# A change to a kernel

A Trainium2 kernel in raw Bass. Each change is traced through the code before it is run; then its result is given, and at the end why.

## The inputs

From the reference program:

~~~python
kernel_name = 'mk_flamingo_gated_d2_seqx_r8_944c7f'
~~~

The reference program's inputs, by name, type and shape:

~~~text
x: float32 [4, 256, 256]
ctx_2048: float32 [4, 256, 256]
mask_BxS2_ik0: int32 [4, 256]
g_xattn: float32 [2]
g_ffn: float32 [2]
L0_xattn_Wq: float32 [256, 256]
L0_xattn_bq: float32 [256]
L0_xattn_Wk: float32 [256, 256]
L0_xattn_bk: float32 [256]
L0_xattn_Wv: float32 [256, 256]
L0_xattn_bv: float32 [256]
L0_xattn_Wo: float32 [256, 256]
L0_xattn_bo: float32 [256]
L0_xattn_ln_gamma: float32 [256]
L0_xattn_ln_beta: float32 [256]
L0_xattn_residual_scale: float32 []
L0_ffn_W1: float32 [7, 256, 256]
L0_ffn_Wg: float32 [7, 256, 256]
L0_ffn_W2: float32 [7, 256, 256]
L0_ffn_Ws1: float32 [256, 256]
L0_ffn_Wsg: float32 [256, 256]
L0_ffn_Ws2: float32 [256, 256]
L0_ffn_gate_w: float32 [256, 7]
L0_ffn_gate_b: float32 [7]
L0_ffn_biases: float32 [7]
L1_xattn_Wi: float32 [768, 16]
L1_xattn_bi: float32 [16]
L1_xattn_Wf: float32 [768, 16]
L1_xattn_bf: float32 [16]
L1_xattn_ln_scale: float32 [256]
L1_ffn_w_gate: float32 [1024, 256]
L1_ffn_w_up: float32 [1024, 256]
L1_ffn_w_down: float32 [256, 1024]
~~~

## The kernel

This version passes the check below. Parts that the changes do not touch are left out, as marked.

~~~python
from contextlib import ExitStack
import numpy as np
import concourse.bass as bass
from concourse import mybir
P = 128
F32, F32R, BF16, U32, I32, F8 = (mybir.dt.float32, mybir.dt.float32r, mybir.dt.bfloat16, mybir.dt.uint32, mybir.dt.int32,
                                 mybir.dt.float8e4)
ALU = mybir.AluOpType
ACT = mybir.ActivationFunctionType
AX = mybir.AxisListType
K_TERM = (0, 0, 0, 1, 1, 1, 2, 2)
Q_TERM = (0, 1, 2, 0, 1, 2, 0, 1)
# ... lines 13 to 28 left out
PROJECT_BANK = (4, 5, 6, 7, 4, 5, 4, 5)
# ... lines 30 to 54 left out
def step_order(NX):
    st = lambda name, *ix: [(name, i) for i in (ix or (0,))]
    plan = st("key_masks") + st("ln_in", 0) + st("ln_root", 0) + st("turn", 0, 1, 2) + st("bias_turn") + st("project", 0) + st("turn", 3)
    plan += st("ln_out", 0) + st("project", 2) + st("turn", 4, 5) + st("mask_turn") + st("project", 1)
    def attention(g, first=0):
# ... lines 60 to 67 left out
        return [st("score", 4 * g + j) + st("clamp", 4 * g + j) + late[j] for j in range(4)]
    def attention_end(g):
        w = g // 2
        return [st("turn1", g - 1) + st("values", g), st("normalise", g - 1) + st("values_copy", g),
                st("turn2", g - 1) + st("turn2_copy", g - 1) + st("turn1", g), st("normalise", g) + st("wo", w - 1),
                st("turn2", g) + st("turn2_copy", g), st("wo", w)]
    first = attention(0)
    plan += flat(first[:2]) + st("project", 3) + st("turn", 6, 7) + st("ln_in", 1) + st("ln_root", 1) + flat(first[2:]) + st("v_project", 0)
    plan += st("ln_out", 1) + flat(attention(1)) + st("v_project", 1) + st("tanh")
    plan += weave(attention(2), st("turn", 8, 9)) + weave(attention(3), st("turn", 10, 11))
    end = attention_end(3)
    plan += end[0] + end[1] + st("project", 4) + end[2] + st("project", 5) + end[3] + end[4] + st("project", 6) + end[5]
    plan += st("delta_in", 0) + st("delta_root", 0) + st("project", 7) + st("v_project", 2, 3) + st("score", 16, 17)
    plan += st("delta_mid", 0) + st("delta_out", 0) + st("score", 18, 19) + st("ln_in", 2) + st("score", 20, 21) + st("ln_root", 2)
    plan += st("ln_out", 2) + st("score", 22, 23) + st("clamp", 16, 17, 18, 19) + st("xt", 0) + st("route", 0) + st("x_split", 0)
    rest = [st("values", 4) + st("clamp", 20, 21) + st("values_copy", 4) + st("route_rank", 0), st("clamp", 22, 23) + st("route_weigh", 0)]
    def expert(k, mx=None):
        now = st("gate", 2 * k) + st("up", 2 * k)
        if SPLIT_FROM < k + 1 < 2 * NX:
            now += st("w_split", k + 1)
        if k:
            now += st("out", 2 * k - 2)
        if mx is not None and mx < 12:
            now += st("mx_quantise", mx)
        now += st("gate", 2 * k + 1)
        if mx is not None and mx < 12:
            now += st("mx_grids", mx)
# ... lines 95 to 101 left out
    plan += st("w_split", 3)
    chain = st("delta_in", 1) + st("delta_root", 1) + st("delta_mid", 1) + st("delta_out", 1) + st("ln_in", 3) + st("ln_root", 3) + st("ln_out", 3)
    plan += weave(expert(3, 0) + expert(4, 1) + expert(5, 2), chain)
    plan += weave(expert(6, 3), st("xt", 1) + st("route", 1)) + st("x_split", 1) + weave(expert(7, 4), st("route_rank", 1) + st("route_weigh", 1))
    def cells(g, first=0):
        units = []
        for j in range(4):
            w = 4 * g + j
# ... lines 110 to 117 stand in the diff
                if j == 3:
                    u = st("turn3", g - 1) + u + st("cell_normalise", g - 1)
            if g % 4 == 0:
                u = [[], st("turn_gates", g // 4), st("spread", g // 4), st("state", g // 2)][j] + u
            if g % 4 == 1 and j == 2:
                u = st("state", g // 2 + 1) + u
# ... lines 124 to 127 left out
    def prepare(n):
        return st("ln_in", 4 + n) + st("ln_root", 4 + n) + st("ln_out", 4 + n) + st("xt", 2 + n) + st("q_high", 2 * n, 2 * n + 1) \
            + st("gate_rows", n) + st("q_split", 2 * n) + st("gate_scan", n) + st("q_split", 2 * n + 1) + st("gate_split", n) \
            + st("gate_decay", n) + st("gate_place", n)
    def finish(n):
        return st("cell_in", n) + st("cell_mid", n) + st("cell_out", n) + st("ln_in", 6 + n) + st("ln_root", 6 + n) + st("ln_out", 6 + n)
# ... lines 134 to 137 left out
    plan += st("out", 30, 31) + st("quantise", 0) + st("accumulate", 30, 31)
    line = [(1, 0), (2, 1), (3, 2), (4, None), (5, 3), (6, 4), (7, 5), (8, 6), (9, 7)]
    def stage_d(j):
# ... lines 141 to 149 left out
        return [now("last", 4, True) + early, part(0), part(1) + late, now("quantise", 0) + now("down", 3, True)]
# ... lines 151 to 157 left out
def flamingo_layers(nc, a, out):
    B, S, D = a["x"].shape
    NT = B * S // P
    KC = D // P
    H = 16
    HD = D // H
    HC = H // KC
    NE = a["L0_ffn_W1"].shape[0]
    TOP = 3
    NI = a["L1_ffn_w_gate"].shape[0]
    HALF = 512
# ... lines 169 to 172 left out
    with ExitStack() as ctx_:
# ... lines 174 to 187 left out
        hid_x = sb("hid_x", [P, HALF])
# ... lines 189 to 217 left out
        identb = sb("identb", [P, P], BF16)
        tri = sb("tri", [P, P], BF16)
# ... lines 220 to 234 left out
        tg = sb("tg", [P, 4])
# ... lines 236 to 245 left out
        st = sb("st", [P, NT, 6])
# ... lines 247 to 255 left out
        cw = sb("cw", [P, NT, NE + 1])
        gtmp = sb("gtmp", [P, 6, S])
        npart = pvs[:, :, :].rearrange("p a t -> p (a t)").bitcast(BF16)[:, 0:6 * S].rearrange("p (q t) -> p q t", q=3)
        kdecay = cmp_[:, :, :, :, :].rearrange("p a t e f -> p (a t e f)")[:, 0:D]
# ... lines 260 to 272 left out
        NQ = NT + NH
# ... lines 274 to 279 left out
        dexp_slot = lambda w: dexp[:, w % 2, :] if w < 16 or w % 4 < 2 else silu_sb[:, w % 2, :]
        probs_r = sb_rounded("probs_r", [P, 2, HC, 2 * S], "probs")
        tok_r = sb_rounded("tok_r", [P, NT, D], "tok")
        parts_r = sb_rounded("parts_r", [P, KC, HALF], "parts")
        xnT_r = sb_rounded("xnT_r", [P, KC, NT * P], "xnT")
        wexp_r = sb_rounded("wexp_r", [P, WR, 3, KC, D], "wexp")
        w_high = [probs_r[:, q, :, 384:512] for q in range(2)]
        x_high = [tok_r[:, TH * n:TH * n + TH, :].rearrange("p i d -> p (i d)").rearrange("p (c t) -> p c t", c=KC)
                  for n in range(2)]
# ... lines 289 to 295 stand in the diff
            turned evacuated projected kmask_made key_rows0 key_rows1 query_rows0 query_rows1 v_projected v_placed
            normed xt_turned xt_evacuated ck_stored cq_stored
            scores_done exp_done clamp_done pv_done pv_copied t1_done ctx_normed t2_done t2_copied
            wo_done wo_biased
            logits_done logits_read rexp_in rexp_out a_done b_done w_high_ready w_low_ready x_high_ready x_low_ready sigmoid_done silu_ready h_ready o_done x2_acc
# ... lines 301 to 307 stand in the diff
        names += [f"{n}_loaded{i}" for n in ("wg", "w2") for i in range(WR)]
        names += [f"{n}_stacked{u}" for n in "kq" for u in range(4)]
        s = {n: sem(n) for n in names}
        block = ctx_.enter_context(nc.Block())
        tiles = lambda ap: ap.rearrange("b s d -> (b s) d").rearrange("(i p) d -> p i d", p=P)
        rows = lambda ap: ap.rearrange("(c p) d -> p c d", p=P)
        x_dram, ctx_dram, out_dram = tiles(a["x"]), tiles(a["ctx_2048"]), tiles(out)
# ... lines 315 to 341 left out
        project_order = [i for name, i in plan if name == "project"]
# ... lines 343 to 347 left out
        def _(sp):
            load_ctx = lambda n: sp.dma_start(ctx[:, 4 * n:4 * n + 4, :], ctx_dram[:, 4 * n:4 * n + 4, :]).then_inc(s[f"ctx_loaded{n}"], 16)
# ... lines 350 to 353 left out
            sp.dma_start(bv[:, :], a["L0_xattn_bv"].partition_broadcast(P)).then_inc(s["bv_loaded"], 16)
            for dst, src in small_loads[:3]:
                sp.dma_start(dst, src, allow_slow_non_contiguous=True).then_inc(s["small_loaded"], 16)
            for dst, src in small_loads[3:]:
                sp.dma_start(dst, src, allow_slow_non_contiguous=True).then_inc(s["late_loaded"], 16)
            sp.dma_start(gw[:, :, :], rows(a["L0_ffn_gate_w"])).then_inc(s["router_loaded"], 16)
            def load_expert(k, which):
                e = k % (NE + 1)
                for j in which:
                    src = a["L0_ffn_Ws" + "1g2"[j]] if e == 0 else a["L0_ffn_W" + "1g2"[j]][e - 1]
                    signal = s[f"w2_loaded{k % WR}" if j == 2 else f"wg_loaded{k % WR}"]
                    sp.dma_start(wexp[:, k % WR, j, :, :], rows(src)).then_inc(signal, 16)
            def load_mx(i):
# ... lines 367 to 372 left out
                sp.dma_start(dst, src).then_inc(s[f"mx_loaded{i % 2}"], 16)
# ... lines 374 to 377 left out
            def up(w):
                k = w // 2
                if w % 2 == 1 and k + WR < NK:
                    sp.wait_ge(s["b_done"], w + 1)
                    load_expert(k + WR, (0, 1))
            def out(o):
                k = o // 2
                if o % 2 == 1 and k + WR < NK:
                    sp.wait_ge(s["o_done"], o + 1)
                    load_expert(k + WR, (2,))
            def mx_quantise(i):
                if i + 2 < NMX:
                    sp.wait_ge(s["mx_quant"], i + 1)
                    load_mx(i + 2)
            def q_split(u):
                sp.wait_ge(s[f"q_split{u % 2}"], u // 2 + 1)
                store_parts(sp, 0, u, "cq_stored", u + 1)
                if u >= 2:
                    sp.wait_ge(s["qk_done"], 8 * (u - 1))
                stack_load(sp, qrep, u % 2, 0, u, Q_TERM, s[f"q_stacked{u}"])
            def ln_in(k):
                if k == 4:
                    sp.wait_ge(s["ck_stored"], 16 * 4)
                    sp.wait_ge(s["scores_done"], 32)
                    for u in range(2):
                        stack_load(sp, krep, u, 1, u, K_TERM, s[f"k_stacked{u}"])
            def cell_values(g):
                if g in (1, 3):
                    sp.wait_ge(s["qk_done"], 4 * (g + 1))
                    u = (g + 3) // 2
                    stack_load(sp, krep, u % 2, 1, u, K_TERM, s[f"k_stacked{u}"])
            def last(i):
                sp.wait_ge(s["x_final"], i + 1)
                sp.dma_start(out_dram[:, i, :], x[:, i, :]).then_inc(s["out_stored"], 16)
            first_experts()
            steps = dict(up=up, out=out, mx_quantise=mx_quantise, q_split=q_split, ln_in=ln_in,
                         cell_values=cell_values, last=last)
            for name, i in plan:
                if name in steps:
                    steps[name](i)
            sp.wait_ge(s["out_stored"], 16 * NT)
        @block.gpsimd
        def _(gp):
# ... lines 421 to 423 left out
            gp.affine_select(out=identf[:, :], in_=identf[:, :], compare_op=ALU.not_equal, fill=1.0, base=0,
                             pattern=[[-1, P]], channel_multiplier=1).then_inc(s["idf_made"], 1)
            gp.wait_ge(s["idf_made"], 1)
            gp.tensor_copy(identb[:, :], identf[:, :]).then_inc(s["idb_made"], 1)
            for j, bb in enumerate(("bk", "bq")):
# ... lines 429 to 434 left out
            blocks = lambda ap: ap.unsqueeze(2).broadcast_to([P, ap.shape[1], 32])
            def mx_quantise(i):
                y, grid = mxraw[:, i % 2, :], mx_grid[:, i % 2, :]
                gp.wait_ge(s["mx_scaled"], i + 1)
# ... lines 439 to 445 left out
            def quantise(k):
                if k == NQ - 1:
                    return
                gp.wait_ge(s["q_rounded"], k + 1)
                if k >= 2:
                    gp.wait_ge(s["q_turned"], k - 1)
                gp.tensor_tensor(b3(q_out[:, k % 2, :]), b3(q8[:, k % 2, :]), blocks(bl[:, k % 2, 3, :]),
                                 ALU.mult).then_inc(s["q_ready"], 1)
# ... lines 454 to 456 left out
            gp.tensor_scalar(lng[:, :], lng[:, :], tg[:, 0:1], 1.0, ALU.mult, ALU.mult).then_inc(s["gscaled"], 1)
            gp.tensor_scalar(lsc[:, :], lsc[:, :], tg[:, 1:2], 1.0, ALU.mult, ALU.mult).then_inc(s["gscaled"], 1)
            seq.wait(k)
            gp.wait_ge(s["normed"], NT)
# ... lines 461 to 466 left out
            seq.add(gp.affine_select(out=tri[:, :], in_=tri[:, :], compare_op=ALU.is_ge, fill=FAR, base=0,
                                     pattern=[[1, P]], channel_multiplier=-1))
            m = seq.add(gp.memset(later[:, :, :], 1.0))
            seq.wait(m)
            gp.affine_select(out=later[:, :, :], in_=later[:, :, :], compare_op=ALU.is_gt, fill=0.0, base=0,
                             pattern=[[1, NE], [-1, NE]], channel_multiplier=0).then_inc(s["later_made"], 1)
            seq.add(gp.memset(sel[:, :, :], 0.0))
            gp.wait_ge(s["x_beta"], NT)
            seq.add(gp.memset(head_rows, 0.0))
            seq.wait()
            for q in range(3):
                for sign in range(2):
                    row = sel[32 * q:32 * q + 32, sign, :]
                    seq.add(gp.affine_select(out=row, in_=row, compare_op=ALU.not_equal, fill=1.0 - 2.0 * sign, base=0,
                                             pattern=[[-1, H]], channel_multiplier=1))
            for b in range(B):
                for c in range(KC):
                    row = head_rows[32 * b:32 * b + 32, c, :].rearrange("p (h d) -> p h d", d=HD)
                    seq.add(gp.affine_select(out=row, in_=row, compare_op=ALU.not_equal, fill=1.0, base=-HC * c,
                                             pattern=[[-1, HC], [0, HD]], channel_multiplier=1))
# ... lines 487 to 490 left out
            for j, nm in enumerate(("Wi", "Wf")):
                for r in range(3):
                    gp.dma_start(wgi[:, r, :, j, :], a["L1_xattn_" + nm][r * D:(r + 1) * D, :].rearrange("(c p) h -> p c h", p=P)).then_inc(s["gate_loaded"], 16)
# ... lines 494 to 507 left out
            def x_split(n):
# ... lines 509 to 524 left out
            seq.add(gp.affine_select(out=own, in_=own, compare_op=ALU.is_ge, fill=0.0, base=0,
                                     pattern=[[0, KC], [-HD, HC]], channel_multiplier=1))
            seq.wait()
            seq.add(gp.affine_select(out=own, in_=own, compare_op=ALU.is_ge, fill=0.0, base=HD - 1,
                                     pattern=[[0, KC], [HD, HC]], channel_multiplier=-1))
# ... lines 530 to 535 left out
            for i in range(NT):
                gp.tensor_scalar(vaug[:, i, 0:H * VS].rearrange("p (h v) -> p h v", v=VS)[:, :, 0:HD],
                                 ctx[:, i, :].rearrange("p (h v) -> p h v", v=HD), 1.0, 1.0, ALU.mult, ALU.mult).then_inc(s["ctx_v_placed"], 1)
            def w_split(k):
# ... lines 540 to 543 left out
            def q_split(u):
# ... lines 545 to 553 left out
            def state(b):
                n = b // 2
                gp.wait_ge(s["ge_copied"], n + 1)
                if b >= 1:
                    gp.wait_ge(s["state_done"], b)
                keys = vaug[:, 2 * b, 0:H * VS].rearrange("p (h v) -> p h v", v=VS)[:, :, 0:HD]
# ... lines 560 to 570 stand in the diff
        @block.tensor
        def _(pe):
            read_by = {}
            def claim(b, reader, count):
                if b in read_by:
                    pe.wait_ge(*read_by[b])
                read_by[b] = (s[reader], count)
            def warm_up():
                pe.wait_ge(s["idb_made"], 1)
                for _ in range(8):
                    pe.matmul(bank[:, 6, :].rearrange("p (q t) -> p q t", q=4), identb[:, :],
                              identb[:, :].unsqueeze(1).broadcast_to([P, 4, P]), start=True, stop=True)
            def bias_turn(_):
                pe.wait_ge(s["qkb_loaded"], 32)
                claim(7, "bias_placed", 3)
                pe.transpose(bank[:, 7, 0:2 * KC], bias_rows, identf[0:2 * KC, 0:2 * KC]).then_inc(s["small_turned"], 1)
            def mask_turn(_):
                pe.wait_ge(s["mask_copied"], 1)
                claim(7, "mask_placed", 1)
                pe.transpose(bank[:, 7, 0:NT], mask_f, identf[0:NT, 0:NT]).then_inc(s["small_turned"], 1)
            def turn(f):
# ... lines 592 to 594 left out
                claim(TURN_BANK[f], "evacuated", f + 1)
# ... lines 596 to 611 left out
            def project(u):
# ... lines 613 to 615 left out
                bk = PROJECT_BANK[u]
# ... lines 617 to 630 left out
            def score(u):
                g, jj = u // 4, u % 4
                n, c, b, col = group(g)
                bk = score_bank(u)
# ... lines 635 to 676 left out
            def wo(w):
                bk = 4 + w % 2
# ... lines 679 to 743 left out
            def mx_turn(i):
# ... lines 745 to 747 left out
                for q in range(4):
                    m = pe.transpose(bank[:, 7, 64 * q:64 * q + 64].bitcast(BF16), mq[:, i % 2, P * q:P * q + P], identb[:, :])
                m.then_inc(s["mx_turned"], 1)
            def gate_rows(n):
                pe.wait_ge(s["xt_evacuated"], 4 + 2 * n + 2)
                pe.wait_ge(s["consts_made"], 1)
                claim(6, "gate_z", n + 1)
                for kind in range(2):
                    for kk in range(4):
                        for b in (2 * n, 2 * n + 1):
                            src = (xnT if kk < 2 else ctxT)[:, kk % 2, S * b:S * b + S]
                            m = pe.matmul(bank[32 * b:32 * b + 32, 6, S * kind:S * kind + S], wgate[:, kk, kind, :], src,
                                          start=(kk == 0), stop=(kk == 3), skip_group_check=True)
                m.then_inc(s["gates_done"], 1)
            def turn_gates(n):
                pe.wait_ge(s["em_out"], n + 1)
                pe.wait_ge(s["decay_out"], 2 * (n + 1))
                claim(7, "ge_copied", n + 1)
# ... lines 766 to 769 left out
            def spread(n):
                pe.wait_ge(s["decay_out"], 2 * (n + 1))
                claim(6, "qstate_ready", n + 1)
                claim(7, "qstate_ready", n + 1)
# ... lines 774 to 778 left out
            def state(b):
                pe.wait_ge(s["keys_ready"], b + 1)
                claim(7, "state_ready", b + 1)
                w = HC * VS
                for c in range(KC):
                    m = pe.matmul(bank[:, 7, w * c:w * c + w], kdecay[:, P * c:P * c + P], vaug[:, 2 * b, w * c:w * c + w],
                                  start=True, stop=True)
                m.then_inc(s["state_done"], 1)
            def cell_exponent(w):
                g, j = w // 4, 2 * (w % 4)
                n, c, b, _ = group(g)
# ... lines 790 to 801 stand in the diff
                                  start=False, stop=(a == 1), skip_group_check=True)
                m.then_inc(s["e_done"], 1)
            def cell_score(w):
                g, j = w // 4, 2 * (w % 4)
                n, c, b, col = group(g)
                bk = cell_bank(w)[1]
                claim(bk, "c_done", w + 1)
# ... lines 809 to 811 left out
                for q in range(2):
                    for a in range(2):
                        at = slice(col + P * a, col + P * a + P)
                        m = pe.matmul(bank[:, bk, S * q + P * a:S * q + P * a + P], krep[:, slot, j + q, at], qrep[:, slot, j + q, at],
                                      start=True, stop=True)
                m.then_inc(s["qk_done"], 1)
            def cell_values(g):
                n, c, b, _ = group(g)
                pe.wait_ge(s["c_done"], 4 * (g + 1))
                pe.wait_ge(s["qstate_ready"], n + 1)
                pe.wait_ge(s["state_ready"], b + 1)
                if g == 0:
                    pe.wait_ge(s["ctx_v_placed"], NT)
                claim(6, "pvc_copied", g + 1)
                for half in range(2):
                    for kc in range(2):
                        at = S * half + P * kc
                        if kc == 1:
                            pe.matmul(bank[:, 6, at:at + P], state_sb(b)[:, 2 * c + half, :], qstate[:, c, b % 2, :],
                                      start=True, stop=False, skip_group_check=True)
                        for q in range(4):
                            j = 4 * half + q
                            h0 = (HC * c + j) * VS
                            m = pe.matmul(bank[32 * q:32 * q + 32, 6, at:at + P], vaug[:, 2 * b + kc, h0:h0 + 32],
                                          probs[:, g % 2, j, P * kc:P * kc + P], start=(kc == 0), stop=True, skip_group_check=True)
                m.then_inc(s["pvc_done"], 1)
            def turn3(g):
                pe.wait_ge(s["pvc_copied"], g + 1)
                claim(7, "h_placed", g + 1)
                turn_heads(pvs[:, g % 2, :], s["t3_done"])
            def q_turn(k):
                if k == NQ - 1:
                    pe.wait_ge(s["last_q_ready"], 1)
                else:
                    pe.wait_ge(s["q_ready"], k + 1)
                n = q_half(k)
                if n is not None:
                    bk, reader, count = 6, "xqt_copied", n + 1
                else:
                    bk, reader, count = 6 + q_tile(k) % 2, "it_copied", q_tile(k) + 1
                claim(bk, reader, count)
                for q in range(8):
                    place = 4 * (q % 2) + q // 2 if n is not None else q
                    m = pe.transpose(bank[:, bk, 64 * place:64 * place + 64].bitcast(BF16),
                                     q_out[:, k % 2, P * q:P * q + P], identb[:, :])
                m.then_inc(s["q_turned"], 1)
            def gate_up(y):
                i, hf = y // 2, y % 2
                pe.wait_ge(s["xqt_copied"], i // TH + 1)
                for r, wt, reader in ((0, wgT, "sil_done"), (1, wuT, "inter_ready")):
                    claim(2 * (y % 2) + r, reader, y + 1)
                    for k in range(KC):
                        m = pe.matmul(bank[:, 2 * (y % 2) + r, :], xqT[:, k, P * i:P * i + P], wt[:, k, 512 * hf:512 * hf + 512],
                                      start=(k == 0), stop=(k == KC - 1))
                m.then_inc(s["gu_done"], 1)
            def down(i):
                pe.wait_ge(s["it_copied"], i + 1)
                claim(4 + i % 2, "x_final", i + 1)
                for k in range(8):
                    m = pe.matmul(bank[:, 4 + i % 2, 0:D], itT[:, i % 2, k, :], wdT[:, k, :], start=(k == 0), stop=(k == 7))
                m.then_inc(s["dn_done"], 1)
            warm_up()
            steps = dict(bias_turn=bias_turn, mask_turn=mask_turn, turn=turn, project=project, v_project=v_project, score=score, values=values, turn1=turn1, turn2=turn2,
                         wo=wo, xt=xt, route=route, gate=gate, up=up, out=out, mx_turn=mx_turn, gate_rows=gate_rows,
                         turn_gates=turn_gates, spread=spread, state=state, cell_exponent=cell_exponent, cell_score=cell_score,
                         cell_values=cell_values, turn3=turn3, q_turn=q_turn, gate_up=gate_up, down=down)
            for name, i in plan:
                if name in steps:
                    steps[name](i)
        @block.scalar
        def _(act):
# ... lines 883 to 886 left out
            def turn(f):
# ... lines 888 to 894 left out
                act.activation(dst, bank[:, TURN_BANK[f], :], ACT.Copy).then_inc(s["evacuated"], 1)
            def bias_turn(_):
                act.wait_ge(s["small_turned"], 1)
                act.wait_ge(s["kmask_made"], 2)
                for parity in range(2):
                    act.activation(bkm[:, parity, :], bank[:, 7, 0:KC], ACT.Copy, scale=kmask[:, parity:parity + 1]).then_inc(s["bias_placed"], 1)
                act.activation(bqk[:, :, :].rearrange("p j c -> p (j c)"), bank[:, 7, 0:2 * KC], ACT.Copy).then_inc(s["bias_placed"], 1)
            def project(u):
# ... lines 903 to 912 left out
                for parity in range(2):
                    act.activation(krows[:, parity, c, HALF * n:HALF * n + HALF], bank[:, PROJECT_BANK[u], :], ACT.Identity,
                                   bias=bkm[:, parity, c:c + 1], scale=kmask[:, parity:parity + 1]).then_inc(s[f"key_rows{c}"], 1)
            def tanh(_):
                act.wait_ge(s["small_loaded"], 16 * 3)
                act.activation(tg[:, :], gates[:, :], ACT.Tanh).then_inc(s["tanh_done"], 1)
            def score(u):
                g, jj = u // 4, u % 4
                bk = score_bank(u)
# ... lines 922 to 926 left out
                act.activation(score_probs(u), bank[:, bk:bk + 2, :], ACT.Exp,
                               scale=1.0 / float(np.sqrt(HD))).then_inc(s["exp_done"], 1)
            def w_split(k):
# ... lines 930 to 935 left out
                act.activation(w_high[k % 2], raw, ACT.Copy).then_inc(s["w_high_ready"], 1)
            def x_split(n):
                act.wait_ge(s["xt_turned"], 2 * n + 2)
                act.wait_ge(s["xt_evacuated"], 2 * n + 2)
                act.activation(x_high[n], xnT[:, :, HALF * n:HALF * n + HALF], ACT.Copy).then_inc(s["x_high_ready"], 1)
            def values_copy(g):
# ... lines 942 to 944 left out
                act.activation(pvs[:, g % 2, :], bank[:, 6, :], ACT.Copy).then_inc(s["pv_copied"], 1)
            def cell_values_copy(g):
                act.wait_ge(s["pvc_done"], g + 1)
                if g >= 2:
                    act.wait_ge(s["t3_done"], g - 1)
                act.activation(pvs[:, g % 2, :], bank[:, 6, :], ACT.Copy).then_inc(s["pvc_copied"], 1)
            def turn2_copy(g):
                n, c, b, _ = group(g)
                act.wait_ge(s["t2_done"], g + 1)
                act.activation(xnT[:, c, S * b:S * b + S], bank[:, 7, 0:S], ACT.Copy).then_inc(s["t2_copied"], 1)
            def xt(u):
                for c in range(KC):
                    act.wait_ge(s["xt_turned"], 2 * u + c + 1)
                    act.activation(xnT[:, c, HALF * (u % 2):HALF * (u % 2) + HALF], bank[:, XT_BANK[u] + c, :],
                                   ACT.Copy).then_inc(s["xt_evacuated"], 1)
# ... lines 960 to 962 left out
            def gate(w):
# ... lines 964 to 967 left out
                act.activation(silu_sb[:, w % 2, :], bank[:, 0, :], ACT.Silu if direct else ACT.Tanh, scale=1.0 if direct else 0.5).then_inc(s["sigmoid_done"], 1)
            def mx_turn(i):
                act.wait_ge(s["mx_turned"], i + 1)
                if i == 0:
                    act.wait_ge(s["ctx_v_placed"], NT)
# ... lines 973 to 980 left out
                act.activation(dst, src, ACT.Copy).then_inc(s["mx_evac"], 1)
            def q_high(u):
# ... lines 983 to 985 left out
                act.activation(parts[:, u, 0, :], xnT[:, c, HALF * n:HALF * n + HALF], ACT.Copy).then_inc(s["qh1"], 1)
            def gate_rows(n):
                r = slice(64 * n, 64 * n + 64)
                act.wait_ge(s["gate_z"], n + 1)
                k = seq.add(act.activation(gtmp[r, 5, :], gtmp[r, 5, :], ACT.Exp, scale=-1.0))
                seq.wait(k)
                act.activation(gtmp[r, 5, :], gtmp[r, 5, :], ACT.Ln, bias=1.0).then_inc(s["gate_abs"], 1)
            def gate_decay(n):
                r = slice(64 * n, 64 * n + 64)
                act.wait_ge(s["decay_in"], n + 1)
                act.activation(gtmp[r, 4, 0:P], gtmp[r, 1, 0:P], ACT.Exp, scale=-1.0, bias=gtmp[r, 0, P - 1:P]).then_inc(s["decay_out"], 1)
                act.activation(gtmp[r, 4, P:S], gtmp[r, 0, P:S], ACT.Exp, bias=last_max[r, :]).then_inc(s["decay_out"], 1)
                act.wait_ge(s["em_in"], n + 1)
                act.activation(gtmp[r, 5, :], gtmp[r, 2, :], ACT.Exp, scale=-1.0).then_inc(s["em_out"], 1)
            def turn_gates(n):
                act.wait_ge(s["ge_turned"], n + 1)
                act.activation(geT[:, n, :, :].rearrange("p q r -> p (q r)"), bank[:, 7, 0:192], ACT.Copy).then_inc(s["ge_copied"], 1)
            def cell_exponent(w):
                bk = cell_bank(w)[0]
                act.wait_ge(s["e_done"], w + 1)
                if w >= 2:
                    act.wait_ge(s["c_done"], w - 1 if w < 20 else w - 3)
                act.activation(dexp_slot(w), bank[:, bk, :], ACT.Exp).then_inc(s["d_done"], 1)
            def cell_in(n):
                act.wait_ge(s["h_centred"], n + 1)
                act.activation(mt[:, :, :].rearrange("p a t -> p (a t)"), tok[:, TH * n:TH * n + TH, :].rearrange("p t d -> p (t d)"),
                               ACT.Square).then_inc(s["h_squared"], 1)
            def q_turn(k):
                act.wait_ge(s["q_turned"], k + 1)
                n = q_half(k)
                if n is not None:
                    act.activation(xqT[:, :, HALF * n:HALF * n + HALF], bank[:, 6, :].bitcast(BF16).rearrange("p (c t) -> p c t", c=2),
                                   ACT.Copy).then_inc(s["xqt_copied"], 1)
                    return
                i = q_tile(k)
                if i >= 2:
                    act.wait_ge(s["dn_done"], i - 1)
                act.activation(itT[:, i % 2, :, :].rearrange("p k t -> p (k t)"), bank[:, 6 + i % 2, :].bitcast(BF16),
                               ACT.Copy).then_inc(s["it_copied"], 1)
            def gate_up(y):
                act.wait_ge(s["gu_done"], y + 1)
                if y >= 2:
                    act.wait_ge(s["inter_ready"], y - 1)
                act.activation(sil2[:, y % 2, :], bank[:, 2 * (y % 2), :], ACT.Silu).then_inc(s["sil_done"], 1)
            steps = dict(turn=turn, project=project, tanh=tanh, score=score, values_copy=values_copy, turn2_copy=turn2_copy,
                         bias_turn=bias_turn, cell_values_copy=cell_values_copy, w_split=w_split, x_split=x_split, xt=xt, route=route,
                         gate=gate, mx_turn=mx_turn, q_high=q_high, gate_rows=gate_rows, gate_decay=gate_decay,
                         turn_gates=turn_gates, cell_exponent=cell_exponent, cell_in=cell_in, q_turn=q_turn, gate_up=gate_up)
            for name, i in plan:
                if name in steps:
                    steps[name](i)
        @block.vector
        def _(v):
            seq = Count(v, s["v_seq"])
# ... lines 1040 to 1081 left out
            def project(u):
# ... lines 1083 to 1101 left out
            def mask_turn(_):
# ... lines 1103 to 1105 left out
                v.tensor_scalar(hi[:, :], bank[:, 7, 0:NT], 0.5, E50, ALU.is_gt, ALU.mult).then_inc(s["mask_placed"], 1)
# ... lines 1107 to 1118 left out
            def tanh(_):
# ... lines 1120 to 1146 left out
            def wo(w):
# ... lines 1148 to 1150 left out
                v.tensor_tensor(tok[:, 2 * w:2 * w + 2, :], bank[:, 4 + w % 2, :].rearrange("p (t d) -> p t d", t=2),
                                bo[:, :].unsqueeze(1).broadcast_to([P, 2, D]), ALU.add).then_inc(s["wo_biased"], 1)
# ... lines 1153 to 1179 left out
            def route(n):
# ... lines 1181 to 1184 left out
                v.tensor_tensor(lgt, bank[:, XT_BANK[n], 0:8 * TH].rearrange("p (t e) -> p t e", e=8)[:, :, 0:NE],
                                gb[:, :].unsqueeze(1).broadcast_to([P, TH, NE]), ALU.add).then_inc(s["logits_read"], 1)
# ... lines 1187 to 1258 left out
            def mx_quantise(i):
# ... lines 1260 to 1269 left out
            def mx_grids(i):
# ... lines 1271 to 1276 left out
                v.tensor_scalar(grid, grid, 1.0, 1.5 * 2.0 ** 22, ALU.max, ALU.mult).then_inc(s["mx_scaled"], 1)
            def q_split(u):
# ... lines 1279 to 1325 left out
            def spread(n):
                v.wait_ge(s["decay_spread"], n + 1)
                if n == 1:
                    v.wait_ge(s["pvc_done"], 4)
# ... lines 1330 to 1332 left out
            def state(b):
                v.wait_ge(s["state_done"], b + 1)
                if b >= 2:
                    v.wait_ge(s["pvc_done"], 4)
                blocks = bank[:, 7, 0:H * VS].rearrange("p (r h v) -> p r h v", r=4, v=VS)
                own = head_cols.rearrange("p (r h) -> p r h", r=4).unsqueeze(3).broadcast_to([P, 4, 4, VS])
                v.tensor_tensor(state_sb(b).rearrange("p r (h v) -> p r h v", v=32)[:, :, :, 0:VS], blocks, own, ALU.mult).then_inc(s["state_ready"], 1)
# ... lines 1340 to 1346 stand in the diff
                    v.wait_ge(s["pvc_done"], g - 1)
                pair = lambda ap: ap.rearrange("p (q t) -> p q t", q=2)
                v.scalar_tensor_tensor(probs[:, g % 2, j:j + 2, 0:S], pair(bank[:, cell_bank(w)[1], :]), 1.0 / float(np.sqrt(HD)),
                                       pair(dexp_slot(w)), ALU.mult, ALU.mult).then_inc(s["c_done"], 1)
            def cell_normalise(g):
                n, c, b, _ = group(g)
                v.wait_ge(s["t3_done"], g + 1)
# ... lines 1354 to 1367 left out
                v.tensor_tensor(dst, t[:, :, :, 0:HD], r2(1).unsqueeze(3).broadcast_to([P, 2, HC, HD]), ALU.mult).then_inc(s["h_placed"], 1)
            def cell_in(n):
                v.wait_ge(s["h_placed"], 4 * (n + 1))
# ... lines 1371 to 1375 left out
                v.tensor_tensor(h3, h3, hstat[:, 1, n, :].unsqueeze(2).broadcast_to([P, 64, HD]), ALU.subtract).then_inc(s["h_centred"], 1)
            def cell_mid(n):
                v.wait_ge(s["h_squared"], n + 1)
# ... lines 1379 to 1382 left out
            def cell_out(n):
                v.wait_ge(s["h_scaled"], n + 1)
# ... lines 1385 to 1388 left out
                seq.add(v.tensor_tensor(h3, h3, hstat[:, 4, n, :].unsqueeze(2).broadcast_to([P, 64, HD]), ALU.mult))
# ... lines 1390 to 1392 left out
            def quantise(k):
# ... lines 1394 to 1396 left out
                else:
                    v.wait_ge(s["inter_ready"], 2 * (q_tile(k) + 1))
                if k == 0:
                    v.wait_ge(s["mx_quant"], NMX)
                if k >= 2:
                    v.wait_ge(s["q_ready"], k - 1)
# ... lines 1403 to 1412 left out
                v.tensor_scalar(q8[:, b, :], q_tmp, lim, -lim, ALU.min, ALU.max, saturate=False).then_inc(s["q_rounded"], 1)
                if k == NQ - 1:
                    v.wait_ge(s["q_rounded"], k + 1)
                    v.wait_ge(s["q_turned"], k - 1)
                    v.tensor_tensor(b3(q_out[:, b, :]), b3(q8[:, b, :]), blocks(bl[:, b, 3, :]), ALU.mult).then_inc(s["last_q_ready"], 1)
            def product(y):
                i, hf = y // 2, y % 2
                v.wait_ge(s["sil_done"], y + 1)
                v.tensor_tensor(inter[:, i % 2, 512 * hf:512 * hf + 512], bank[:, 2 * hf + 1, :], sil2[:, hf, :],
                                ALU.mult).then_inc(s["inter_ready"], 1)
            def last(i):
                v.wait_ge(s["dn_done"], i + 1)
                v.scalar_tensor_tensor(x[:, i, :], bank[:, 4 + i % 2, 0:D], tg[:, 3:4], x[:, i, :], ALU.mult, ALU.add).then_inc(s["x_final"], 1)
            steps = dict(key_masks=key_masks, mask_turn=mask_turn, ln_in=ln_in, ln_root=ln_root, ln_out=ln_out, project=project,
                         v_project=v_project, tanh=tanh, clamp=clamp, normalise=normalise, wo=wo, delta_in=delta_in, delta_root=delta_root,
                         delta_mid=delta_mid, delta_out=delta_out, route=route, route_rank=route_rank, route_weigh=route_weigh, up=up, accumulate=accumulate, mx_quantise=mx_quantise, mx_grids=mx_grids,
                         q_split=q_split, gate_rows=gate_rows, gate_scan=gate_scan, gate_split=gate_split,
                         gate_place=gate_place, spread=spread, state=state, cell_score=cell_score,
                         cell_normalise=cell_normalise, cell_in=cell_in, cell_mid=cell_mid, cell_out=cell_out,
                         quantise=quantise, product=product, last=last)
            for name, i in plan:
                if name in steps:
                    steps[name](i)
# ... lines 1436 to 1454 left out
~~~

## The check

Each version is built for the chip and then run in the instruction-level simulator with its race detector on. The run must end, and the outputs must be finite and agree with the reference within bounds. A version can fail by a data race, a semaphore race, a deadlock, NaN or inf, wrong values, a read of memory that it has not written, or a refusal by the build. The simulator fills memory that was never written with NaN and refuses most reads of bytes that still belong to an earlier tile. The race detector takes semaphore waits and drains, with what follows from them, as order. Queue order serves between TensorE's matmuls and transposes, except in the row-tile case below; on another engine it does not order a compute instruction's write after an earlier compute instruction's read, whatever the distance. It also counts as data races, when nothing orders them, two engines on one PSUM bank and 32-partition quadrant, reads included; two matmuls from different row tiles of one tiling mode into one bank and quadrant; and two Pool instructions in which different Q7 cores both read or both write the same 16 partitions, the cores being counted from each operand's start partition. A wait on an engine's compute instruction covers its earlier compute instructions. Most reads of SBUF or PSUM bytes last written under another tensor's name are refused, padding included.

## Change 1, to the kernel above

~~~diff
--- before.py
+++ after.py
@@ -110,8 +110,12 @@
             u = st("cell_score", w)
             if w % 16 == 0:
                 u = st("cell_exponent", w) + u
-            if w % 16 < 15:
-                u = u + st("cell_exponent", w + 1)
+            ahead = 1 if w < 16 else 2
+            if w % 16 == 0:
+                for k in range(1, ahead):
+                    u = u + st("cell_exponent", w + k)
+            if w % 16 + ahead < 16:
+                u = u + st("cell_exponent", w + ahead)
             if g > first:
                 if j == 1:
                     u = st("cell_values", g - 1) + u + st("cell_values_copy", g - 1)
@@ -289,7 +293,6 @@
         x_low = [parts_r[:, :, :], xnT_r[:, :, HALF:2 * HALF]]
         bank = ctx_.enter_context(nc.psum_tensor("bank", [P, 8, 512], F32))
         part_dram = nc.dram_tensor("part_dram", (2, 4, 3, P, HALF), BF16, kind="Internal").ap()
-        print("SBUF",nc.sbuf_base)
         names = """ctx_loaded0 ctx_loaded1 x_loaded0 x_loaded1 qkb_loaded mask_loaded bv_loaded small_loaded late_loaded router_loaded gate_loaded
             idf_made idb_made vones_made consts_made gscaled tanh_done x_beta
             mask_copied later_made small_turned bias_placed mask_placed
@@ -301,7 +304,7 @@
             mx_quant mx_turned mx_evac kl1 qh1 q_split0 q_split1 ctx_v_placed
             gates_done gate_z gate_abs em_in em_out ge_turned ge_copied mb_ready
             decay_in decay_out decay_spread qstate_ready keys_ready state_done state_ready
-            e_done d_done qk_done c_done pvc_done pvc_copied t3_done h_placed h_centred h_squared h_scaled
+            e_done d_done d_masked qk_done c_done pvc_done pvc_copied t3_done h_placed h_centred h_squared h_scaled
             mx_scaled q_rounded q_ready last_q_ready q_turned xqt_copied gu_done sil_done inter_ready it_copied dn_done x_final out_stored
             v_seq a_seq g_seq""".split()
         names += [f"w_loaded{i}" for i in range(4)] + [f"mx_loaded{i}" for i in range(2)]
@@ -560,11 +563,18 @@
                 decay = geT[:, n, 2, 32 * (b % 2):32 * (b % 2) + H]
                 gp.tensor_tensor(kdecay.rearrange("p (h d) -> p h d", d=HD), keys, decay.unsqueeze(2).broadcast_to([P, H, HD]),
                                  ALU.mult).then_inc(s["keys_ready"], 1)
+            def cell_exponent(w):
+                if w < 16:
+                    return
+                gp.wait_ge(s["d_done"], w + 1)
+                decays = dexp_slot(w).rearrange("p (a t) -> p a t", a=4)
+                gp.affine_select(out=decays, in_=decays, compare_op=ALU.is_ge, fill=0.0, base=0,
+                                 pattern=[[0, 4], [1, P]], channel_multiplier=-1).then_inc(s["d_masked"], 1)
             def cell_in(n):
                 gp.wait_ge(s["h_centred"], n + 1)
                 gp.tensor_tensor(pvs[:, :, :].rearrange("p a (u d) -> p (a u) d", d=D), tok[:, TH * n:TH * n + TH, :],
                                  lsc[:, :].unsqueeze(1).broadcast_to([P, TH, D]), ALU.mult).then_inc(s["h_scaled"], 1)
-            steps = dict(w_split=w_split, x_split=x_split, mx_grids=mx_quantise, q_split=q_split, state=state, cell_in=cell_in, quantise=quantise)
+            steps = dict(w_split=w_split, x_split=x_split, mx_grids=mx_quantise, q_split=q_split, state=state, cell_exponent=cell_exponent, cell_in=cell_in, quantise=quantise)
             for name, i in plan:
                 if name in steps and (name, i) != ("x_split", 0):
                     steps[name](i)
@@ -790,12 +800,13 @@
                 bk = cell_bank(w)[0]
                 claim(bk, "d_done", w + 1)
                 pe.wait_ge(s["mb_ready"], 3 * 2 * (n + 1))
-                pe.matmul(bank[:, bk, :].rearrange("p (a t) -> p a t", a=4), identb[:, :], tri[:, :].unsqueeze(1).broadcast_to([P, 4, P]),
-                          start=True, stop=False, skip_group_check=True)
+                if w < 16:
+                    pe.matmul(bank[:, bk, :].rearrange("p (a t) -> p a t", a=4), identb[:, :], tri[:, :].unsqueeze(1).broadcast_to([P, 4, P]),
+                              start=True, stop=False, skip_group_check=True)
                 h = HC * c + j
                 for q in range(2):
                     pe.matmul(bank[:, bk, S * q:S * q + S], sel[:, 0, h + q:h + q + 1].broadcast_to([96, P]), mb[:, b, 0:S],
-                              start=False, stop=False, skip_group_check=True)
+                              start=(w >= 16 and q == 0), stop=False, skip_group_check=True)
                 for a in range(2):
                     m = pe.matmul(bank[:, bk, :].rearrange("p (q t) -> p q t", q=2)[:, :, P * a:P * a + P],
                                   mb[:, b, S + P * a:S + P * a + P], sel[:, 1, h:h + 2].unsqueeze(2).broadcast_to([96, 2, P]),
@@ -1340,7 +1351,10 @@
             def cell_score(w):
                 g, j = w // 4, 2 * (w % 4)
                 v.wait_ge(s["qk_done"], w + 1)
-                v.wait_ge(s["d_done"], w + 1)
+                if w < 16:
+                    v.wait_ge(s["d_done"], w + 1)
+                else:
+                    v.wait_ge(s["d_masked"], w - 15)
                 if w == 0:
                     v.wait_ge(s["pv_done"], 8)
                 if g >= 2 and j == 0:
~~~

### Trace

1. Hunks in order.
- Plan: lookahead of `cell_exponent` becomes 2 for w >= 16.
- The `print` of `nc.sbuf_base` goes.
- A semaphore `d_masked` is added.
- Pool gains `cell_exponent(w)` for w >= 16: an in-place `affine_select` on `dexp_slot(w)` (`dexp` or `silu_sb`), incrementing `d_masked`.
- Pool's `steps` gains that entry.
- TensorE: the `identb` by `tri` matmul runs only for w < 16; for later w the q == 0 matmul starts the group in bank `cell_bank(w)[0]`.
- VectorE `cell_score`: for w >= 16 it waits on `d_masked` at w - 15 instead of `d_done`.

2. Plan, by hand. For w = 0, `ahead` is 1, `range(1, 1)` is empty, and exponent 1 is added; w = 14 adds 15; w = 15 has 15 + 1 = 16 and adds none. So the first half is as before. w = 16 gives E16, S16, E17, E18; w = 17 gives S17, E19; w = 23 gives S23, E25; w = 29 gives S29, E31; w = 30 and 31 add none. Each of 0..31 is emitted once, in rising order, so the counts on `e_done` and `d_done` keep their meaning.

3. Does running two ahead overwrite a slot still in use? `dexp_slot` gives E16 `dexp` 0, E17 `dexp` 1, E18 `silu_sb` 0, E19 `silu_sb` 1, E20 `dexp` 0. ScalarE waits `c_done` at `w - 1 if w < 20 else w - 3`. E16 waits 15, which is S14, the last cell before it to read `dexp` 0. E17 waits 16 (S15). E18 waits 17 and E19 waits 18. E20 waits 17, which is S16, the reader of `dexp` 0. E31 waits 28, which is S27, the reader of `silu_sb` 1. Every reuse is four behind and covered.

4. Is `silu_sb` still wanted by the experts when E18 writes it? E18 waits for `c_done` >= 17, so every VectorE instruction placed before S16 is finished. `prepare(1)` starts with `ln_in` 5, the second half's input, while `accumulate` 30 and 31 precede the later stages. The lines that place cells 4 to 7 are left out; the printed order points to the experts being over by w = 16, since that half's cells need their sums.

5. Could the new waits form a cycle? The chain for S16 is: TensorE E16, ScalarE `d_done` 17, Pool wait 17, `d_masked` 1, VectorE wait 16 - 15 = 1. E18 needs `c_done` 17 from S16, which the plan places before it. E19 needs S17, also before it. E20 needs only S16. S18 needs `d_masked` 3, from E18. S31 needs 16, and Pool makes exactly 16 increments. Each edge goes to the same plan item or an earlier one.

6. Pool runs in plan order, so other Pool items can now delay the cells. `state(2)` sits in the w = 19 unit after E20; it waits `ge_copied` 2 from `turn_gates(1)` in the w = 17 unit, and `state_done` 2 from `state(1)`. ScalarE reaches `turn_gates(1)` after E18, which needs only S16. `cell_in(0)` waits on `h_centred`, made by VectorE at the same plan item from `h_placed` 4. `quantise(k)` waits `q_rounded` k + 1 and `q_turned` k - 1; the placing of `quantise` against `q_turn` is in lines left out. No cycle is visible in the printed lines.

7. TensorE claims with the longer lookahead: E18 is issued before S17. A claim waits on the bank's recorded reader, so E18 can wait at most on `d_done` 18 or `c_done` 17, both of earlier items. If S17 takes a bank that E18 used, it waits `d_done` 19, which needs S16 only. Whatever `cell_bank` returns (left out), the claim orders the use and no later item is waited on. `cell_values(4)` waits `c_done` 20, which is S19, and it comes in the w = 21 unit.

8. Is the accumulation still right without the tri matmul? For w >= 16 the q = 0 matmul has `start=True`; by the Trainium skill's PSUM page it clears the written bits of the whole 2 KiB bank on the quadrants written, here all four since the stationary operand has P = 128 columns. It overwrites columns 0:256. The q = 1 matmul has `start=False`, finds columns 256:512 clear and overwrites. The two `a` matmuls then touch columns {0:128, 256:384} and {128:256, 384:512}, all with bits set, and add. No column is read unwritten and no second start drops a sum.

9. Is the mask the same one? `tri` keeps its input where t - p >= 0 and puts FAR elsewhere. The new select has `pattern=[[0, 4], [1, P]]`, `channel_multiplier=-1`, `is_ge`: it keeps where t - p >= 0 in each of the four 128-column blocks and fills 0.0 elsewhere. Before, the exponential of FAR made those entries vanish. Same triangle, same value.

10. The operand: `bank[:, bk, :]` has 512 columns, so `decays` is [P, 4, 128], in SBUF, legal for Pool. It starts at partition 0, so core k stays on its own 16 partitions in every such instruction; in-place selects of this kind already run on `identf` and `own`.

11. Order on the slot bytes: ScalarE writes, Pool waits `d_done` w + 1, VectorE waits `d_masked` w - 15, and ScalarE's next write waits `c_done`, which follows Pool's write through VectorE. `d_masked` has one incrementing engine and starts at zero. These links close write-after-read and write-after-write too.

12. What does the unmasked exponent hold where p > t? FAR used to hold it down. Now it is a cumulative-gate difference over up to 127 steps with the sign reversed, so it can be large and positive; past about 88 an fp32 Exp gives inf in the slot. If forget gates sit near one half, 127 times 0.7 is about 89, so this is conceivable. The gate biases are in lines left out. `affine_select` replaces rather than multiplies, so an inf there becomes 0.0 and never meets `scalar_tensor_tensor`: VectorE waits for `d_masked`. The outputs stay finite. Whether the simulator objects to a transient inf is not shown; the Trainium skill does not say.

13. Weighing. Plan, slots, claims, bits, mask and semaphore chain all close. The residual doubt is a transient inf in `dexp` or `silu_sb` before Pool's select, with the hidden weaving of Pool's other work second. The riskiest new access is Pool's in-place write of the slot between ScalarE and VectorE, closed by `v.wait_ge(s["d_masked"], w - 15)`. The forecast is that this version passes, with an inf on the way as the likeliest failure.

Verdict before the run: it passes the check (chance of passing: 66 in 100).

### Result

The version produced NaN or inf.

~~~text
NonfiniteError: dt.float32@bank_set+1024:[[4096, 128], [1, 512]]_acted has 319 nonfinite elements, 0.48675537109375%
~~~

## Trying a fix

Step 12 found this. Offset 1024 is bank 2, row pitch 4096, 128 by 512 elements; `_acted` marks the activation's result, with 319 of 65536 nonfinite. Pool's select comes after that `ACT.Exp`, so the exponent must be capped before it; restoring `tri` would undo the move.

~~~diff
--- before.py
+++ after.py
@@ -305,5 +305,5 @@
             gates_done gate_z gate_abs em_in em_out ge_turned ge_copied mb_ready
             decay_in decay_out decay_spread qstate_ready keys_ready state_done state_ready
-            e_done d_done d_masked qk_done c_done pvc_done pvc_copied t3_done h_placed h_centred h_squared h_scaled
+            e_done e_capped d_done d_masked qk_done c_done pvc_done pvc_copied t3_done h_placed h_centred h_squared h_scaled
             mx_scaled q_rounded q_ready last_q_ready q_turned xqt_copied gu_done sil_done inter_ready it_copied dn_done x_final out_stored
             v_seq a_seq g_seq""".split()
@@ -1014,5 +1014,8 @@
             def cell_exponent(w):
                 bk = cell_bank(w)[0]
-                act.wait_ge(s["e_done"], w + 1)
+                if w < 16:
+                    act.wait_ge(s["e_done"], w + 1)
+                else:
+                    act.wait_ge(s["e_capped"], w - 15)
                 if w >= 2:
                     act.wait_ge(s["c_done"], w - 1 if w < 20 else w - 3)
@@ -1363,4 +1366,10 @@
                 v.scalar_tensor_tensor(probs[:, g % 2, j:j + 2, 0:S], pair(bank[:, cell_bank(w)[1], :]), 1.0 / float(np.sqrt(HD)),
                                        pair(dexp_slot(w)), ALU.mult, ALU.mult).then_inc(s["c_done"], 1)
+            def cell_exponent(w):
+                if w < 16:
+                    return
+                bk = cell_bank(w)[0]
+                v.wait_ge(s["e_done"], w + 1)
+                v.tensor_scalar(bank[:, bk, :], bank[:, bk, :], 80.0, 80.0, ALU.min, ALU.min).then_inc(s["e_capped"], 1)
             def cell_normalise(g):
                 n, c, b, _ = group(g)
@@ -1442,5 +1451,5 @@
                          delta_mid=delta_mid, delta_out=delta_out, route=route, route_rank=route_rank, route_weigh=route_weigh, up=up, accumulate=accumulate, mx_quantise=mx_quantise, mx_grids=mx_grids,
                          q_split=q_split, gate_rows=gate_rows, gate_scan=gate_scan, gate_split=gate_split,
-                         gate_place=gate_place, spread=spread, state=state, cell_score=cell_score,
+                         gate_place=gate_place, spread=spread, state=state, cell_exponent=cell_exponent, cell_score=cell_score,
                          cell_normalise=cell_normalise, cell_in=cell_in, cell_mid=cell_mid, cell_out=cell_out,
                          quantise=quantise, product=product, last=last)
~~~

Capped at 80, the exponential is about 5.5e34, finite in fp32, and Pool still replaces the entries above the triangle; kept exponents should lie far below 80. ScalarE waits for the cap, TensorE reclaims the bank after `d_done`, so the PSUM accesses are ordered. VectorE's waits point to the same plan item. One semaphore is added. A conflict in the left-out plan lines, or another fault hidden by this stop, remains possible. Chance of passing: 82 in 100.

The patched version passed the check.

The run confirms that the capped exponent passes the check; on a chip nothing was run. The patch cures the fault: the inf no longer arises, and the later cells keep Pool's select and the lookahead of 2 without the `tri` matmul. It gives up ScalarE's direct start on `e_done`, since each of 16 cells now passes through VectorE first. That kept exponents lie far below 80 rests on left-out gate lines.

## Why change 1 failed

The rule comes from the message, which names an activation's result and not an output: an inf in an activation's result counts, even one that a later instruction replaces. Before the change, `FAR` entered the sum ahead of `ACT.Exp` wherever p > t, so the positive difference there never reached the exponential alone.

On a chip likely only the checker objects: by the code, the select discards those entries before `cell_score` reads them. This was not run.

The trace in hindsight. Step 12 found the fault, and step 13 then weighed it wrongly. Step 12 left open whether a transient inf is objected to, although the check lists "NaN or inf" as a failure without limiting it to the outputs. What remained to be judged was whether one arises.

The arithmetic there was also loose: 127 × 0.693 is 88.0, just under the fp32 limit of about 88.7, so forget gates of exactly one half would not overflow by themselves. By the same sum, gates slightly below one half would, and differing input gates could; the lines that make the gates are left out, so which of these occurred is not shown. With four triangles in each cell's bank, and 16 later cells, one such corner suffices. The 319 elements, about 80 in each of four blocks, fit corners some 12 steps deep if the blocks are alike.

Step 9's "Same triangle, same value" holds only after the select; it passed over the value that ScalarE writes first. The patched version bounds that value and leaves the select as it was. Step 3's "Every reuse is four behind" is true only from E20 on: E16 and E17 reuse slots two behind, which their waits cover. Steps 8 and 11, on the accumulation and the slot's order, hold.

To carry over. When a mask moves from before an exponential to after it, bound the unmasked argument against fp32 overflow, and count an inf in the intermediate as a failure where the check forbids one on the way, even if a later select would discard it.
